# A change to a kernel

A Trainium2 kernel in Tile. Each change is traced through the code before it is run; then its result is given, and at the end why.

## The inputs

From the reference program:

~~~python
kernel_name = 'mk_decoder_postln_d1_seqx_r8_1fca56'
~~~

The reference program's inputs, by name, type and shape:

~~~text
x: float32 [32, 64, 512]
ctx_4096: float32 [32, 64, 512]
L0_attn_freqs_cos: float32 [1, 64]
L0_attn_freqs_sin: float32 [1, 64]
L0_attn_wq: float32 [4096, 512]
L0_attn_wk: float32 [1024, 512]
L0_attn_wv: float32 [1024, 512]
L0_attn_wo: float32 [512, 4096]
L0_attn_k_cache: float32 [128, 32, 8, 128]
L0_attn_v_cache: float32 [128, 32, 8, 128]
L0_attn_block_idx: int32 [16]
L0_xattn_Wq: float32 [512, 4096]
L0_xattn_bq: float32 [4096]
L0_xattn_Wkv: float32 [512, 2048]
L0_xattn_bkv: float32 [2048]
L0_xattn_Wo: float32 [4096, 512]
L0_xattn_bo: float32 [512]
L0_ffn_W: float32 [512, 512]
L0_ffn_b: float32 [512]
L0_ffn_A: float32 [8, 512, 16]
L0_ffn_B: float32 [8, 16, 512]
L0_ffn_p_scores: float32 [8]
~~~

## The kernel

This version passes the check below. Parts that the changes do not touch are left out, as marked.

~~~python
import math
from contextlib import ExitStack
import concourse.bass as bass
import concourse.tile as tile
from concourse import mybir
from concourse.masks import make_identity
from concourse._compat import with_exitstack
F32 = mybir.dt.float32
I32 = mybir.dt.int32
AF = mybir.ActivationFunctionType
ALU = mybir.AluOpType
AX = mybir.AxisListType
PSUM = bass.MemoryType.PSUM
P = 128
DIM = 512
NH, NKV, HD = 32, 8, 128
REP = NH // NKV
NT = 2048
SEQ = 64
TB = 512
NTB = NT // TB
TPB = TB // P
NC = DIM // P
# ... lines 24 to 28 left out
SQ = 32
NQD = P // SQ
NBK = NKEY // SQ
# ... lines 32 to 72 left out
):
# ... lines 74 to 76 left out
    small = ctx.enter_context(tc.tile_pool(name="small", bufs=4))
    big = ctx.enter_context(tc.tile_pool(name="big", bufs=1))
# ... lines 79 to 85 left out
    acc = [act.tile([P, TPB, DIM], F32, tag=f"acc{b}", name=f"acc{b}") for b in range(NTB)]
    xT = []
    rooms = act.tile([P, 2, NC, TB], F32, name="xT")
# ... lines 89 to 92 left out
    def load_features(dst, src, tb, queue=nc.sync):
# ... lines 94 to 105 left out
    def bank(shape, name, tag=None):
        if tag in special:
            v = special[tag]
            return v.rearrange("p (a b) -> p a b", a=shape[1])
        return psum[-1].tile(shape, F32, tag=tag or "ps", name=name)
    def transpose_rows(src, dst, j, name, tag=None, eng=None):
        pt = bank([P, NC, P], name, tag)
        for c in range(NC):
            nc.tensor.transpose(pt[:, c, :], src[:, c * P : (c + 1) * P], ident)
        eng = eng or (nc.vector.tensor_copy if j % 2 else nc.scalar.copy)
        eng(dst[:, :, j * P : (j + 1) * P], pt)
    def transpose_block(tb, name, tags):
        for j in range(TPB):
            transpose_rows(acc[tb][:, j, :], xT[tb], j, f"{name}_{tb}_{j}", tags[j])
    def turn_rows(src, room, j):
        nc.vector.transpose(room[:, :, :, j], src.rearrange("p (b f) -> p b f", f=SQ))
    def move_rows(room, dst):
        blocks = room.rearrange("f (c r) t j -> f r c (t j)", r=NQD)
        for a in range(NQD):
            for r in range(NQD):
                nc.sync.dma_start(
                    out=dst[r * SQ : (r + 1) * SQ, :, a * P : (a + 1) * P],
                    in_=blocks[a * SQ : (a + 1) * SQ, r, :, :],
                )
    def layernorm(tb, name):
        for part in layernorm_parts(tb, name):
            part()
    def layernorm_parts(tb, name, by_act=False):
        a = acc[tb]
        rstd = small.tile([P, TPB], F32, tag="rstd", name=f"rstd_{name}_{tb}")
        mv = small.tile([P, TPB, 2], F32, tag="mv", name=f"mv_{name}_{tb}")
        def stats():
            for j in range(TPB):
                st = small.tile([P, 6], F32, tag="st", name=f"st_{name}_{tb}_{j}")
                nc.vector.bn_stats(st, a[:, j, :])
                nc.vector.bn_aggr(mv[:, j, :], st)
            nc.vector.tensor_scalar_add(rstd, mv[:, :, 1], LN_EPS)
            nc.scalar.activation(rstd, rstd, AF.Sqrt)
        def scale():
            nc.vector.reciprocal(rstd, rstd)
            for j in range(TPB):
                nc.vector.tensor_scalar(
# ... lines 148 to 163 stand in the diff
        nc.vector.bn_stats(st, a)
        mv = small.tile([P, 2], F32, tag="mv1", name=f"mv_{name}_{tb}_{j}")
        nc.vector.bn_aggr(mv, st)
        rstd = small.tile([P, 1], F32, tag="rstd1", name=f"rstd_{name}_{tb}_{j}")
        nc.scalar.activation(rstd, mv[:, 1:2], AF.Sqrt, bias=eps)
        nc.vector.reciprocal(rstd, rstd)
        shift = small.tile([P, 1], F32, tag="shift1", name=f"shift_{name}_{tb}_{j}")
        nc.vector.scalar_tensor_tensor(shift, mv[:, 0:1], -1.0, rstd, ALU.mult, ALU.mult)
        nc.scalar.activation(a, a, AF.Identity, bias=shift, scale=rstd)
    HF = DIM // 2
    def quarter(i, j):
        return slice(2 * i, 2 * i + 2), slice(j * HF, (j + 1) * HF)
# ... lines 176 to 185 left out
    def load_quarter(dst, src, i, j, queue=nc.sync):
        r = slice(i * HF, (i + 1) * HF)
        queue.dma_start(
            out=dst, in_=src[r, j * HF : (j + 1) * HF].rearrange("(c p) n -> p c n", p=P)
        )
    def operands(pre, name):
        if pre == "wq":
            return {i: wqs[:, i - 1, :, :] for i in range(1, 8)}
        return {i: big.tile([P, 2, HF], F32, tag=f"{pre}{i}", name=f"{name}_{i}")
# ... lines 195 to 202 left out
    def load_right(src, name, eng, queue=nc.sync, first=None, held=None):
        w = first or load_right_first(src, name, queue)
        for i in range(3, 8):
            w[i] = big.tile([P, 2, HF], F32, tag=f"wo{i}", name=f"{name}_{i}")
# ... lines 207 to 209 left out
        sums = lambda: right_sums(
            eng, w[1], b12, w[2], w[3], {1: w[5], 2: w[6], 3: w[7], 4: w[4]}
        )
        if held is None:
            sums()
        else:
            held.append(sums)
        return w
    def load_right_first(src, name, queue=nc.sync):
        w = {i: big.tile([P, 2, HF], F32, tag=f"wo{i}", name=f"{name}_{i}") for i in (1, 2)}
# ... lines 220 to 227 left out
    def token_sums(src, name, eng, pool=big, tag="tx"):
        b = {(i, j): src[:, quarter(i, j)[0], quarter(i, j)[1]]
             for i in range(2) for j in range(2)}
        t = {i: txs[:, i - 1, :, :] if tag == "tx" else
             pool.tile([P, 2, HF], F32, tag=f"{tag}{i}", name=f"{name}_{i}")
             for i in range(1, 5)}
        right_sums(eng, b[0, 0], b[0, 1], b[1, 0], b[1, 1], t)
# ... lines 235 to 243 stand in the diff
        if fourth_last:
            nc.gpsimd.tensor_tensor(t[3], a[0, 0], a[1, 0], sub)
        nc.gpsimd.tensor_tensor(t[4], a[0, 1], t[2], sub)
        if not fourth_last:
            nc.gpsimd.tensor_tensor(t[3], a[0, 0], a[1, 0], sub)
        return {1: a[0, 0], 2: a[0, 1], 3: t[4], 4: a[1, 1], 5: t[1], 6: t[2], 7: t[3]}
    class Product:
        def __init__(self, left, right, name, tags):
            self.left, self.right, self.name, self.tags = left, right, name, tags
            self.banks = {}
            self.reads = []
        def read(self):
            while self.reads:
                self.reads.pop(0)()
        def mul(self, b, i, first=False):
            if first:
                self.banks[b] = bank([P, 2, HF], f"{self.name}{b}", self.tags[b])
            for m in range(2):
                for k in range(2):
                    nc.tensor.matmul(
                        self.banks[b][:, m, :], self.left[i][:, k, m * P : (m + 1) * P],
                        self.right[i][:, k, :], start=(first and m + k == 0),
# ... lines 266 to 268 left out
    class Queries(Product):
        def __init__(self, left, right, qT, name, tags, bias=None):
            super().__init__(left, right, name, tags)
# ... lines 272 to 284 left out
        def step(self, i):
# ... lines 286 to 326 left out
    def deep_parts(eng, r, a, b, left):
# ... lines 328 to 330 left out
        first, second = [], []
# ... lines 332 to 345 left out
        if left:
# ... lines 347 to 349 left out
            last = (r21, r22, r12)
        else:
# ... lines 352 to 354 left out
            last = (r21, r12, r22)
# ... lines 356 to 361 left out
    class DeepQueries:
# ... lines 363 to 367 left out
        def read(self):
            while self.reads:
                self.reads.pop(0)()
        def step(self, s, i):
# ... lines 372 to 374 left out
            first = i in (1, 5, 2)
# ... lines 376 to 400 left out
        def post(self, s):
            d, g, add = self.d, nc.gpsimd, ALU.add
            if s == 0:
                d1, d5, d7, d6 = (d[:, k, :, :] for k in range(4))
                g.tensor_tensor(d6, d1, d6, add)
                g.tensor_tensor(d7, d6, d7, add)
                self.final(d7, d5, 1, 1)
                g.tensor_tensor(d5, d6, d5, add)
                return []
            else:
                d1, d5, d7 = (d[:, k, :, :] for k in range(3))
                d2, d4, d3 = (d[:, 4 + k, :, :] for k in range(3))
                self.final(d7, d4, 1, 0)
                self.final(d1, d2, 0, 0)
                self.final(d5, d3, 0, 1)
                return [lambda h=h: self.shift(h) for h in (1, 3, 0, 2)]
# ... lines 417 to 421 left out
        def shift(self, h):
            q = self.qT[:, h, :]
            nc.scalar.activation(q, q, AF.Identity, bias=self.bias[h])
    class Projection(Product):
# ... lines 426 to 433 left out
        def step(self, i):
            assert not self.reads
            if i == 1:
                x = self.mul("x", 1, True)
                self.add(x, 0, 1)
                rest = self.acc[:, 2:, :].rearrange("p m (k n) -> p m k n", k=2)
                self.reads.append(lambda: nc.vector.tensor_tensor(
                    rest, x[:, :, None, :].to_broadcast([P, 2, 2, HF]), rest, ALU.add
                ))
            elif i == 2:
                self.add(self.mul("x", 2), 0, 0)
            elif i == 6:
                self.add(self.mul("y", 6, True), 0, 1)
            elif i == 7:
                self.add(self.mul("y", 7), 1, 1)
            elif i == 4:
                self.add(self.mul("y", 4), 1, 0)
            elif i == 5:
                self.add(self.mul("z", 5, True), 1, 1)
            elif i == 3:
                self.add(self.mul("z", 3), 0, 1)
    class KeysValues(Product):
# ... lines 456 to 458 left out
        def mul(self, b, i, first=False):
# ... lines 460 to 479 left out
        def step(self, i):
# ... lines 481 to 522 left out
    def load_kv_left(gp, pre):
        w, loads, sums = kv_left_parts(gp, pre)
# ... lines 525 to 528 left out
    def keys_values(gp, tb, tiles, tags):
        c = {(i, j): tiles[i][:, j, :, :] for i in range(2) for j in range(2)}
        bias = [bk[:, 2 * gp + i : 2 * gp + i + 1] for i in range(2)]
# ... lines 532 to 536 left out
    later = []
    with ExitStack() as ph:
        kv = ph.enter_context(tc.tile_pool(name="kv", bufs=2))
        kc = ph.enter_context(tc.tile_pool(name="kc", bufs=1))
        psum.append(ph.enter_context(tc.tile_pool(name="sps", bufs=1, space=PSUM)))
        sc = ph.enter_context(tc.tile_pool(name="sc", bufs=2, space=PSUM))
        sb = ph.enter_context(tc.tile_pool(name="sa", bufs=2))
        begin = ExitStack()
        begin.enter_context(tc.manual_schedule(engines={
            mybir.EngineType.PE, mybir.EngineType.DVE, mybir.EngineType.Pool,
            mybir.EngineType.Activation, mybir.EngineType.SP,
        }))
# ... lines 549 to 608 left out
        def rotate(g, t0=0, t1=NKT):
            kn = kn_cur[g][:, t0:t1, :].rearrange("p t (d two) -> p t d two", two=2)
            k4 = kr_cur[g][:, t0:t1, :].rearrange("p t (d two) -> p t d two", two=2)
            shape = [P, t1 - t0, HD // 2]
# ... lines 613 to 657 left out
        units = [(g, tb, h) for g in range(NKV) for tb in range(NTB) for h in range(REP)]
        qTs, Ts, pTs, oTs, pos, ps_ = {}, {}, {}, {}, {}, {}
        def scores(n, i):
            g, tb, h = units[n]
            u = f"{g}_{tb}_{h}_{i}"
            s = sc.tile([P, 2, 512], F32, tag="sc", name=f"s{u}")
# ... lines 664 to 672 left out
            nc.scalar.activation(
                p.rearrange("q (a k) -> q a k", a=2), s[:, :, :HALF], AF.Exp,
                bias=nmax, accum_out=den,
# ... lines 676 to 689 left out
        def turn(n, i):
# ... lines 691 to 693 left out
        def move(n, ranges=range(NQD), queue=nc.sync):
            if n // 2 not in pTs:
                pTs[n // 2] = sb.tile([P, NQD, NPC, P], F32, tag="pT", name=f"pT{n // 2}")
            for r in ranges:
                b0, nb, c0 = MOVES[n % 2][r]
                for a in range(NQD):
                    queue.dma_start(
                        out=pTs[n // 2][r * SQ : (r + 1) * SQ, a, c0 : c0 + nb, :],
                        in_=Ts[n][a * SQ : (a + 1) * SQ, b0 : b0 + nb, :, :].rearrange(
                            "p b t k -> p b (t k)"
                        ),
                    )
# ... lines 706 to 717 left out
        def shared_values(n):
# ... lines 719 to 731 left out
            if h == REP - 1:
                left = output_sums(oTs.pop(b), f"so{g}_{tb}")
                pjs[b] = Projection(left, wo_cur[g], tb, f"w{g}_{tb}", {k: "w" for k in "xyz"})
        wq_cur, wo_cur, tok, qrs, pjs, reads = {}, {}, {}, {}, {}, []
        wo_next = {}
        ORDER = (1, 2, 6, 7, 4, 5, 3)
        N = len(units)
        NB = N // REP
# ... lines 740 to 746 left out
        def q_step(n):
            b = n // REP + 1
            if b < NB:
                if b not in qrs:
                    start_queries(b, {"x": "q", "y": "w" if b == 1 else "q", "z": "q"})
                    qrs[b].todo = list((1, 2, 6, 5, 7, 3, 4) if b == 1 else ORDER)
                    qrs[b].early = b == 1
                i = qrs[b].todo.pop(0)
                qrs[b].step(i)
                reads.append(qrs[b].read)
                if i in (5, 7) and not qrs[b].early and not {5, 7} & set(qrs[b].todo):
                    reads.append(qrs[b].corner)
        def w_step(b):
            if not 0 <= b < NB:
                return
            pj = pjs[b]
# ... lines 763 to 815 left out
        first = qrs[0]
# ... lines 817 to 841 left out
        ph.enter_context(tc.manual_schedule(engines={
            mybir.EngineType.PE, mybir.EngineType.DVE, mybir.EngineType.Activation
        }))
        short = {0, 1, 2, *range(N - REP, N - 1)}
        gathers = {4: 0, 5: 1, 6: 2, 8: 3}
        for n in range(N):
# ... lines 848 to 876 left out
            def step(place):
                if n < REP:
                    i = {(0, 0): 7, (0, 2): 4}.get((n, place))
                    if i:
                        last_products(i)
                        if i == 4:
                            token_sums(xTs[1], "tx1", nc.gpsimd)
                    elif (n, place) in ((0, 1), (0, 3), (1, 0), (1, 1), (1, 2), (2, 0), (2, 2)):
                        q_step(n)
                elif steps[place] == "q":
                    q_step(n)
                elif steps[place] == "w":
                    w_step(b - 2 if h < 2 else b - 1)
                flush()
# ... lines 891 to 924 left out
        room = sb.tile([P, NBK, TPB, SQ], F32, tag="T", name="kvroom")
        room = room.rearrange("p b t k -> p (b t k)")
        tiles = [
            room[:, i * 2 * TB : (i + 1) * 2 * TB].rearrange("p (j s n) -> p j s n", j=2, s=2)
            for i in range(2)
        ]
# ... lines 931 to 936 left out
        spare = sc.tile([P, 2, 512], F32, tag="sc", name="kvbank")
# ... lines 938 to 948 left out
        pj = pjs[NB - 1]
        pj.tags = {"x": "w", "y": "po0", "z": "q"}
# ... lines 951 to 962 left out
    with ExitStack() as ph:
        cb = ph.enter_context(tc.tile_pool(name="cb", bufs=1))
# ... lines 965 to 971 left out
        flat = "p a b c -> p (a b c)"
# ... lines 973 to 981 left out
        d_in = cb.tile([P, 7, 4, P], F32, name="d_in")
        kv_room = cb.tile([P, 2, 2, 2, HF], F32, name="kv_room")
        raw0 = kv_room.rearrange("p a b c n -> p (a b c n)").rearrange("p (c n) -> p c n", c=NC)
# ... lines 985 to 989 left out
        def weight_parts(r=raw):
            return deep_parts(nc.gpsimd, r, wl[0], wl[1], True)
        def token_parts(tb, r):
            parts = deep_parts(nc.gpsimd, r, tl[0], tl[1], False)
            for i in range(2):
                parts[i].append(
                    lambda i=i: nc.gpsimd.dma_start(out=tl_all[tb][i], in_=tl[i])
                )
            return parts
        def run(todo, count=None):
            for _ in range(len(todo) if count is None else min(count, len(todo))):
                todo.pop(0)()
        def deep_queries(n, tags):
            g, tb = divmod(n, NTB)
            qTs[n] = big.tile([P, REP, TB], F32, tag="qT", name=f"qTx{g}_{tb}", bufs=2)
            bias = [bq[:, hh : hh + 1] for hh in range(g * REP, (g + 1) * REP)]
            d = d_in if n < 2 or n % 2 else d_2
            return DeepQueries(wl, tl, d, qTs[n], bias, f"qx{g}_{tb}", tags)
        units = [(g, tb) for g in range(NKV) for tb in range(NTB)]
        qTs, kvs, ss, Ts, pTs, oTs, pjs = {}, {}, {}, {}, {}, {}, {}
        def next_operands(n, s):
            if n < len(units):
                nc.sync.dma_start(out=tl[s], in_=tl_all[n % NTB][s])
        def load_kv(n):
            g, tb = units[n]
            kvs[n] = kv_room[:, n % 2, :, :, :]
            nc.sync.dma_start(out=kvs[n], in_=kv_all[g][tb])
        held = []
        def load_xo(g):
# ... lines 1019 to 1030 stand in the diff
            kvw[1], loads, left_ready = kv_left_parts(1, "wo")
            run(loads)
            def add_bias(tb, j):
                for a in (acc[tb][:, j, :], acc[tb][:, j + 1, :]):
                    nc.vector.tensor_tensor(a, a, bo, ALU.add)
            def context_sums(tb):
                encR[tb] = token_sums(encT[tb], f"te{tb}", nc.gpsimd, ke, f"te{tb}_")
            def all_parts(lists):
                for part in lists:
                    run(part)
            pairs = [(gp, tb) for gp in range(NKV // 2) for tb in range(NTB)][1:]
# ... lines 1042 to 1067 stand in the diff
                for s in range(2):
                    for group in ((1, 5), (6, 2), (7,), (3, 4)):
                        for i in group:
# ... lines 1071 to 1077 stand in the diff
            step = 0
            for k, (gp, tb) in enumerate(pairs):
                tiles = [ke.tile([P, 2, 2, HF], F32, tag=f"c{i}", name=f"c{gp}_{tb}_{i}", bufs=2)
                         for i in range(2)]
                pr = keys_values(gp, tb, tiles, {z: f"{z}{k % 2}" for z in "xyz"})
                q = queries(tb - 2, 1 - k % 2) if gp == 3 and tb >= 2 else None
                if q:
                    next(q)
                for i in KV_ORDER:
                    pr.step(i)
                    pr.read()
# ... lines 1089 to 1094 stand in the diff
                    context_sums(3)
                    left_ready()
                if tb == NTB - 1 and gp < 2:
# ... lines 1098 to 1111 stand in the diff
        NPR = TPB // 2
        XYZ = {k: f"w{k}" for k in "xyz"}
        QS = [{"x": "qx", "z": "qz", "w": "qy"}, {"x": "qy", "z": "qz", "w": "qx"}]
        def scores(n):
            for pr in range(2):
                g, tb = units[n]
                s = sc.tile([P, 2 * REP, SEQ], F32, tag="sc", name=f"sx{g}_{tb}_{pr}")
                for i in range(2):
                    for h in range(REP):
                        for b in range(2):
                            c0 = i * P + b * SEQ
                            nc.tensor.matmul(
                                s[b * SEQ : (b + 1) * SEQ, i * REP + h, :],
                                qTs[n][:, h, pr * HF + c0 : pr * HF + c0 + SEQ],
                                kvs[n][:, pr, 0, c0 : c0 + SEQ], start=True, stop=True,
                            )
                ss[n, pr] = s
        def largest(n, pr):
            mxs[pr] = small.tile([P, 2 * REP], F32, tag="mx", name=f"mx{n}_{pr}")
            nc.vector.tensor_reduce(mxs[pr], ss[n, pr], AX.X, ALU.max)
        def exponentials(n, pr):
# ... lines 1133 to 1139 stand in the diff
            dens[pr] = den = small.tile([P, 2 * REP], F32, tag="xden", name=f"denx{n}_{pr}")
            nc.vector.tensor_reduce(den, es[pr], AX.X, ALU.add)
            nc.vector.reciprocal(den, den)
        def weights(n, pr):
            e, den = es[pr], dens[pr]
            for k in range(2 * REP):
                nc.scalar.activation(e[:, k, :], e[:, k, :], AF.Copy, scale=den[:, k : k + 1])
        def turn(n, pr):
            g, tb = units[n]
            if pr == 0:
                Ts[n] = sb.tile([P, 2, TPB * REP, SQ], F32, tag="T", name=f"Tx{g}_{tb}", bufs=1)
            nc.vector.transpose(
                Ts[n][:, :, pr * 2 * REP : (pr + 1) * 2 * REP, :].rearrange("p k r j -> p r k j"),
                es[pr].rearrange("p r (k i) -> p r k i", i=SQ),
            )
        def move(n):
            g, tb = units[n]
            T = Ts.pop(n)
            pT = sb.tile([P, 2, TPB * REP * SQ], F32, tag="pT", name=f"pTx{g}_{tb}", bufs=1)
            for b in range(2):
                for k in range(2):
                    for a in range(2):
                        o, i = b * SEQ + k * SQ, b * SEQ + a * SQ
                        nc.sync.dma_start(
                            out=pT[o : o + SQ, a, :],
                            in_=T[i : i + SQ, k, :, :].rearrange("p r j -> p (r j)"),
                        )
# ... lines 1167 to 1173 stand in the diff
                for b in range(2):
                    name = f"pox{g}_{tb}_{pr}_{b}"
                    po[pr, b] = bank([P, 2, REP * SEQ], name, ("qy", "wz", "wx", "wy")[2 * pr + b])
                for i in range(2):
                    for b in range(2):
                        r = slice(b * SEQ, (b + 1) * SEQ)
                        t = 2 * pr + i
                        nc.tensor.matmul(
                            po[pr, b][:, i, :].rearrange("d (h a j) -> d h a j", h=REP, a=2),
                            kvs[n][r, pr, 1, i * HD : (i + 1) * HD],
# ... lines 1184 to 1188 left out
            bias = bv[:, g : g + 1]
            for pr in range(2):
                for j in range(2):
                    for b in range(2):
                        for i in range(2):
                            dst = o5[j][:, 2 * pr + i, b, :, :, :]
                            src = po[pr, b][:, i, j * HF // 2 : (j + 1) * HF // 2].rearrange(
                                "d (h k q) -> d h k q", h=2, q=TPB
                            )
                            if b == 0:
                                nc.scalar.activation(dst, src, AF.Identity, bias=bias)
                            else:
# ... lines 1201 to 1207 stand in the diff
        def projected(n):
# ... lines 1209 to 1233 stand in the diff
            nc.sync.dma_start(out=wf, in_=wT.rearrange("(c p) n -> p c n", p=P))
            af = wlb[:, NC * DIM : NC * (DIM + P)].rearrange("p (c n) -> p c n", c=NC)
            nc.sync.dma_start(out=af, in_=fa.rearrange("(c p) n -> p c n", p=P))
            bm = tlb[:, :DIM]
            nc.sync.dma_start(out=bm, in_=fbm)
            nc.gpsimd.dma_start(out=bz, in_=fb.partition_broadcast(P))
            for e in range(NE):
                nc.gpsimd.dma_start(
                    out=pe[e * RANK : (e + 1) * RANK, :],
# ... lines 1243 to 1251 stand in the diff
                )
# ... lines 1253 to 1271 stand in the diff
                nc.scalar.activation(sqm, pm, AF.Square, accum_out=nrm[:, 1:2])
                z = sb.tile([P, DIM], F32, tag="en", name=f"z{u}", bufs=3)
                nc.vector.tensor_tensor(z, pz, bz, ALU.add)
                sqz = sb.tile([P, DIM], F32, tag="en", name=f"sqz{u}", bufs=3)
                nc.scalar.activation(sqz, z, AF.Square, scale=CLAMP, accum_out=nrm[:, 0:1])
                nc.gpsimd.tensor_tensor(a, a, z, ALU.add)
                nc.scalar.activation(nrm, nrm, AF.Sqrt)
                gam = small.tile([P, 1], F32, tag="gam", name=f"gam{u}")
                nc.vector.tensor_scalar_add(gam, nrm[:, 1:2], NORM_EPS)
                nc.vector.reciprocal(gam, gam)
                nc.vector.tensor_scalar(gam, gam, nrm[:, 0:1], 1.0, ALU.mult, ALU.min)
# ... lines 1283 to 1439 stand in the diff
    from concourse.bass_utils import run_bass_kernel_spmd
    g = {k: np.asarray(a) for k, a in inputs.items()}
    laid = {
        "x": g["x"].reshape(NT, DIM),
        "xT": g["x"].reshape(NTB, P, TPB, DIM).transpose(3, 0, 2, 1).reshape(DIM, NT),
        "encT": g["ctx_4096"].reshape(NT, DIM).T,
# ... lines 1446 to 1453 left out
        "k_cache": g["L0_attn_k_cache"].reshape(NBLK * BLOCK, NKV * HD),
        "v_cache": g["L0_attn_v_cache"].reshape(NBLK * BLOCK, NKV * HD),
# ... lines 1456 to 1459 left out
        "xbk": g["L0_xattn_bkv"][: NKV * HD].reshape(NKV, HD).T,
        "xbv": g["L0_xattn_bkv"][NKV * HD :].reshape(NKV, HD).T,
# ... lines 1462 to 1465 left out
        "fa": g["L0_ffn_A"].transpose(1, 0, 2).reshape(DIM, NE * RANK),
        "fbm": g["L0_ffn_B"].reshape(NE * RANK, DIM),
# ... lines 1468 to 1472 left out
    for name, a in laid.items():
        a = np.ascontiguousarray(a)
        arrays[f"in_{name}"] = a
        args.append(
            nc.dram_tensor(f"in_{name}", a.shape, mybir.dt.from_np(a.dtype), kind="ExternalInput").ap()
        )
    args.append(nc.dram_tensor("out_0", (NT, DIM), F32, kind="ExternalOutput").ap())
# ... lines 1480 to 1483 left out
~~~

## The check

Each version is built for the chip and then run in the instruction-level simulator with its race detector on. The run must end, and the outputs must be finite and agree with the reference within bounds. A version can fail by a data race, a semaphore race, a deadlock, NaN or inf, wrong values, a read of memory that it has not written, or a refusal by the build. The simulator fills memory that was never written with NaN and refuses most reads of bytes that still belong to an earlier tile. Tile gives a tile its slot at its first write; tiles of one tag take their slots in the order in which the code first writes them, while other ready work may be reordered; a deadlock over slots is found when the kernel is built.

## Change 1, to the kernel above

~~~diff
--- before.py
+++ after.py
@@ -148,16 +148,18 @@
                     a[:, j, :], a[:, j, :], mv[:, j, 0:1], rstd[:, j : j + 1],
                     ALU.subtract, ALU.mult,
                 )
-        def scale_by_act():
+        shift = small.tile([P, TPB], F32, tag="shift", name=f"shift_{name}_{tb}")
+        def head():
             nc.vector.reciprocal(rstd, rstd)
-            shift = small.tile([P, TPB], F32, tag="shift", name=f"shift_{name}_{tb}")
             nc.vector.scalar_tensor_tensor(shift, mv[:, :, 0], -1.0, rstd, ALU.mult, ALU.mult)
-            for j in range(TPB):
-                nc.scalar.activation(
-                    a[:, j, :], a[:, j, :], AF.Identity, bias=shift[:, j : j + 1],
-                    scale=rstd[:, j : j + 1],
-                )
-        return stats, scale_by_act if by_act else scale
+        def piece(j):
+            nc.scalar.activation(
+                a[:, j, :], a[:, j, :], AF.Identity, bias=shift[:, j : j + 1],
+                scale=rstd[:, j : j + 1],
+            )
+        if by_act:
+            return stats, [head, *(lambda j=j: piece(j) for j in range(TPB))]
+        return stats, scale
     def layernorm_tile(tb, j, name):
         a = acc[tb][:, j, :]
         st = small.tile([P, 6], F32, tag="st", name=f"st_{name}_{tb}_{j}")
@@ -235,9 +237,10 @@
         return {1: b[0, 0], 2: b[1, 0], 3: b[1, 1], 4: t[4], 5: t[1], 6: t[2], 7: t[3]}
     def output_tiles(name):
         return [big.tile([P, 2, TB], F32, tag=f"oT{j}", name=f"{name}_{j}") for j in range(2)]
-    def output_sums(o, name, fourth_last=True):
+    def output_sums(o, name, fourth_last=True, t=None):
         a = {(i, j): o[j][:, :, i * HF : (i + 1) * HF] for i in range(2) for j in range(2)}
-        t = {i: big.tile([P, 2, HF], F32, tag=f"so{i}", name=f"{name}_{i}") for i in range(1, 5)}
+        t = t or {i: big.tile([P, 2, HF], F32, tag=f"so{i}", name=f"{name}_{i}")
+                  for i in range(1, 5)}
         sub = ALU.subtract
         nc.gpsimd.tensor_tensor(t[1], a[1, 0], a[1, 1], ALU.add)
         nc.gpsimd.tensor_tensor(t[2], t[1], a[0, 0], sub)
@@ -1019,12 +1022,15 @@
             wo_cur[g] = load_right(
                 xwo[g * REP * HD : (g + 1) * REP * HD, :], f"xwo{g}", nc.gpsimd, held=held
             )
+        units_order = ExitStack()
+        units_order.enter_context(tc.manual_schedule(engines={
+            mybir.EngineType.PE, mybir.EngineType.Pool, mybir.EngineType.DVE,
+            mybir.EngineType.Activation,
+        }))
+        shifts = []
         with ExitStack() as st:
             ke = st.enter_context(tc.tile_pool(name="ke", bufs=1))
             psum.append(st.enter_context(tc.tile_pool(name="kps", bufs=1, space=PSUM)))
-            st.enter_context(tc.manual_schedule(engines={
-                mybir.EngineType.PE, mybir.EngineType.DVE, mybir.EngineType.Pool
-            }))
             for tb in range(2, NTB):
                 encT[tb] = ke.tile([P, NC, TB], F32, tag=f"encT{tb}", name=f"encT{tb}")
                 load_features(encT[tb], encT_in, tb)
@@ -1042,26 +1048,34 @@
             room = d_in.rearrange(flat)[:, : NC * TB].rearrange(
                 "p (b k j) -> p b k j", b=DIM // SQ, k=SQ
             )
-            fill = {}
+            fill, scaling = {}, {}
             def place(step, todo, long=False):
                 while step in fill or long and step % 7 not in (1, 3, 6):
                     step += 1
                 fill[step] = [todo]
                 return step + 1
             for k, tb in enumerate((1, 2, 3, 0)):
-                stats, scale = layernorm_parts(tb, "a", by_act=True)
+                stats, (head, *pieces) = layernorm_parts(tb, "a", by_act=True)
                 i = place(17 * k, stats, True)
-                i = place(i + 1, scale) + 1
-                for j in range(TPB):
-                    i = place(i, lambda tb=tb, j=j: turn_rows(acc[tb][:, j, :], room, j))
-                fill[i - 1].append(lambda: move_rows(room, raw0))
-                fill.setdefault(i + 5, []).append(
-                    lambda tb=tb: all_parts(token_parts(tb, raw0))
-                )
+                i = place(i, head)
+                j = 0
+                while j < TPB:
+                    while i % 7 not in (2, 5):
+                        i += 1
+                    scaling.setdefault(i, []).extend(pieces[j : j + 2])
+                    for jj in (j, j + 1):
+                        last = place(
+                            i + 1 + jj - j, lambda tb=tb, j=jj: turn_rows(acc[tb][:, j, :], room, j)
+                        ) - 1
+                    i, j = i + 1, j + 2
+                fill[last].append(lambda: move_rows(room, raw0))
+                i = last + 7
+                while i % 7 not in (2, 5):
+                    i += 1
+                scaling.setdefault(i, []).append(lambda tb=tb: all_parts(token_parts(tb, raw0)))
+                i = last + 1
                 for j in (0, 2):
-                    while i in fill:
-                        i += 1
-                    fill[i] = [lambda tb=tb, j=j: add_bias(tb, j)]
+                    i = place(i, lambda tb=tb, j=j: add_bias(tb, j))
             def queries(n, p):
                 x, y, z = (f"{b}{p}" for b in "xyz")
                 q = deep_queries(n, [{"x": x, "z": z, "w": y}, {"x": y, "z": z, "w": x}])
@@ -1071,7 +1085,7 @@
                             q.step(s, i)
                             q.read()
                         if i == 4:
-                            run(q.post(s))
+                            shifts.extend(q.post(s))
                             next_operands(n + 1, s)
                         yield
             context_sums(2)
@@ -1089,6 +1103,12 @@
                     if q:
                         next(q, None)
                     run(fill.pop(step, []))
+                    run(scaling.pop(step, []))
+                    if gp == 3 and tb == 3 and i == 5:
+                        run(shifts)
+                    if gp == 3 and tb == 0 and i == 2:
+                        run(first)
+                        run(second)
                     step += 1
                 store_kv(gp, tb, tiles)
                 if (gp, tb) == (0, 1):
@@ -1098,14 +1118,15 @@
                     kvw[gp + 2] = load_kv_left(gp + 2, ("wq", "wo")[gp])
                 if tb == NTB - 1 and gp == 2:
                     load_xq(0, raw0)
-                    all_parts(weight_parts(raw0))
+                    first, second = weight_parts(raw0)
                 if gp == 3 and tb == 2:
                     load_xq(1)
                     for n in range(2):
                         load_kv(n)
-            assert not fill
+            assert not fill and not scaling
             psum.pop()
         sb = ph.enter_context(tc.tile_pool(name="xa", bufs=2))
+        exps = [sb.tile([P, 2 * REP, SEQ], F32, name=f"exps{i}", bufs=1) for i in range(2)]
         d_2 = sb.tile([P, 7, 4, P], F32, name="d_2", bufs=1)
         psum.append(ph.enter_context(tc.tile_pool(name="xps", bufs=1, space=PSUM)))
         sc = ph.enter_context(tc.tile_pool(name="xsc", bufs=2, space=PSUM))
@@ -1133,7 +1154,7 @@
             g, tb = units[n]
             s = ss.pop((n, pr))
             shape = [P, 2 * REP, SEQ]
-            es[pr] = e = sb.tile(shape, F32, tag="e", name=f"ex{g}_{tb}_{pr}")
+            es[pr] = e = exps[pr]
             nc.vector.tensor_tensor(e, s, mxs[pr][:, :, None].to_broadcast(shape), ALU.subtract)
             nc.scalar.activation(e, e, AF.Exp, scale=SCALE)
         def denominators(n, pr):
@@ -1167,7 +1188,14 @@
             pTs[n] = pT
         def attend(n):
             g, tb = units[n]
-            oTs[n] = output_tiles(f"oTx{g}_{tb}")
+            sums = None
+            if n == LAST:
+                oTs[n] = [d_in.rearrange(flat)[:, j * 2 * TB : (j + 1) * 2 * TB].rearrange(
+                    "p (i n) -> p i n", i=2) for j in range(2)]
+                sums = {i: d_2.rearrange(flat)[:, i * TB - TB : i * TB].rearrange(
+                    "p (k n) -> p k n", k=2) for i in range(1, 5)}
+            else:
+                oTs[n] = output_tiles(f"oTx{g}_{tb}")
             o5 = [o.rearrange("d h (q t b k) -> d t b h k q", t=TPB, b=2, q=TPB) for o in oTs[n]]
             po = {}
             for pr in range(2):
@@ -1201,7 +1229,7 @@
                                 nc.vector.tensor_scalar(dst, src, bias, None, ALU.add)
             if 0 < n < N - 1:
                 load_kv(n + 1)
-            left = output_sums(oTs.pop(n), f"sox{g}_{tb}", False)
+            left = output_sums(oTs.pop(n), f"sox{g}_{tb}", False, sums)
             run(held)
             pjs[n] = Projection(left, wo_cur[g], tb, f"wx{g}_{tb}", XYZ)
             del pTs[n], kvs[n]
@@ -1209,25 +1237,15 @@
             g, tb = units[n]
             del pjs[n]
             if g == NKV - 1:
-                stats, scale = layernorm_parts(tb, "x", by_act=True)
-                due.append(stats)
-                scales.append(scale)
+                norms[tb] = layernorm_parts(tb, "x", by_act=True)
                 xT.append((raw, wqs.rearrange(flat)[:, : NC * TB].rearrange(
                     "p (c n) -> p c n", c=NC), rooms[:, 0, :, :], rooms[:, 1, :, :])[tb])
-                if tb < 2:
-                    later.append(lambda: turn_block(tb))
-                else:
-                    later.append(lambda: transpose_block(tb, "x2", FREE))
-        def turn_block(tb):
+        def turn_parts(tb):
             room = sb.tile([P, DIM // SQ, SQ, TPB], F32, tag="room", name=f"room2_{tb}", bufs=1)
-            for j in range(TPB):
-                turns.append(lambda j=j: turn_rows(acc[tb][:, j, :], room, j))
-            turns.append(lambda: move_rows(room, xT[tb]))
-        def a_turn():
-            if turns:
-                turns.pop(0)()
-                if len(turns) == 1:
-                    turns.pop(0)()
+            parts = [lambda j=j: turn_rows(acc[tb][:, j, :], room, j) for j in range(TPB)]
+            return parts, lambda: move_rows(room, xT[tb])
+        def transpose_tile(tb, j, tag):
+            return lambda: transpose_rows(acc[tb][:, j, :], xT[tb], j, f"x2_{tb}_{j}", tag)
         def load_ffn():
             wlb, tlb = (t[1].rearrange("p j i n -> p (j i n)") for t in (wl, tl))
             wf = wlb[:, : NC * DIM].rearrange("p (c n) -> p c n", c=NC)
@@ -1243,9 +1261,13 @@
                     in_=fp[e : e + 1].partition_broadcast(RANK),
                 )
             ffn_w.extend((wf, af, bm))
-        def feed_forward(tb, between=None):
+        def feed_forward(tb, ptag, ztags, mtags, between={}):
             wf, af, bm = ffn_w
-            pu = sc.tile([P, TB], F32, tag="sc", name=f"pu{tb}")
+            def any_bank(n, tag, name):
+                if tag == "sc":
+                    return sc.tile([P, n], F32, tag="sc", name=name)
+                return bank([P, n], name, tag)
+            pu = any_bank(TB, ptag, f"pu{tb}")
             for c in range(NC):
                 nc.tensor.matmul(
                     pu, af[:, c, :], xT[tb][:, c, :], start=(c == 0), stop=(c == NC - 1)
@@ -1253,19 +1275,18 @@
             uT = sb.tile([P, TB], F32, tag="uT", name=f"uT{tb}")
             nc.vector.tensor_scalar(uT, pu, pe, None, ALU.mult)
             for i in range(TPB):
-                if between and i == TPB - 1:
-                    between()
+                run(between.get(i, []))
                 u = f"{tb}_{i}"
                 cols = slice(i, None, TPB) if tb < 2 else slice(i * P, (i + 1) * P)
                 a = acc[tb][:, i, :]
-                pz = bank([P, DIM], f"pz{u}", (("qx", "qz") * 2 if tb < 2 else FREE)[i])
-                pm = (sc.tile([P, DIM], F32, tag="sc", name=f"pm{u}") if tb < 2 or i % 2 else
-                      bank([P, DIM], f"pm{u}", ("qy", "wz")[i // 2]))
+                pz = any_bank(DIM, ztags[i], f"pz{u}")
+                pm = any_bank(DIM, mtags[i], f"pm{u}")
+                late = (0, TPB - 1) if tb < 2 else (0,)
                 for c in range(NC):
                     nc.tensor.matmul(
                         pz, xT[tb][:, c, cols], wf[:, c, :], start=(c == 0), stop=(c == NC - 1)
                     )
-                    if c == (NC - 1 if i == 0 else 1):
+                    if c == (NC - 1 if i in late else 1):
                         nc.tensor.matmul(pm, uT[:, cols], bm, start=True, stop=True)
                 nrm = small.tile([P, 2], F32, tag="nrm", name=f"nrm{u}")
                 sqm = sb.tile([P, DIM], F32, tag="en", name=f"sqm{u}", bufs=3)
@@ -1283,157 +1304,175 @@
                 nc.vector.scalar_tensor_tensor(a, pm, gam, a, ALU.mult, ALU.add)
                 layernorm_tile(tb, i, "f")
                 nc.sync.dma_start(out=rows(out, tb)[:, i, :], in_=a)
-        FREE = ("qx", "qz", "wx", "wy")
-        ffn_w, turns = [], []
+        ffn_w, norms = [], {}
         N = len(units)
         load_kv(0)
-        units_order = ExitStack()
-        units_order.enter_context(tc.manual_schedule(engines={
-            mybir.EngineType.PE, mybir.EngineType.Pool, mybir.EngineType.DVE,
-            mybir.EngineType.Activation,
-        }))
         def parts(n, *made):
             for part, pr in made:
-                if n < N:
-                    part(n, pr)
-        due, prep, shifts = [], [], []
-        mxs, es, dens, scales = {}, {}, {}, []
+                part(n, pr)
+        prep = []
+        mxs, es, dens = {}, {}, {}
         LAST = N - 1
-        SKIP = N - NTB - 2
-        for n in range(N + 1):
-            if n == LAST:
-                units_order.close()
-                ph.enter_context(tc.manual_schedule(
-                    engines={mybir.EngineType.PE, mybir.EngineType.Pool}
-                ))
-            m = n + 2 if n < SKIP else n + 1 if SKIP < n < LAST else None
-            if m:
-                qn = deep_queries(m, QS if n else [QS[0], {"x": "wx", "z": "wz", "w": "wy"}])
+        def w(n, *products):
+            for i in products:
+                pjs[n].step(i)
+                pjs[n].read()
+                if i == products[-1] and i == 4:
+                    projected(n)
+        for n in range(LAST - 1):
+            m = n + 2
+            qn = deep_queries(m, QS if n else [QS[0], {"x": "wx", "z": "wz", "w": "wy"}])
             def q_step(s, *products):
-                for i in products if m else ():
+                for i in products:
                     qn.step(s, i)
                     qn.read()
             def q_sums(s):
-                if not m:
-                    return
                 if s:
                     own = qn.post(s)
-                    if m == n + 1:
-                        shifts.extend(own)
                     run(shifts)
-                    if m > n + 1:
-                        shifts.extend(own)
+                    shifts.extend(own)
                 else:
                     qn.post(s)
                 next_operands(m + 1, s)
                 if prep:
                     run(prep.pop(0))
-            def w(i):
-                if n == 0:
-                    return
-                pj = pjs[n - 1]
-                pj.step(i)
-                pj.reads.pop(0)()
-                if i == 4:
-                    projected(n - 1)
-            def w_rest():
-                if n:
-                    pjs[n - 1].read()
-            if n > 1:
-                attend(n - 1)
-            if n == N:
-                run(scales)
-                run(later)
-                feed_forward(1)
-            elif n != 1:
-                scores(n)
-            parts(n, (largest, 0), (largest, 1))
-            q_step(0, 1)
             if n == 0:
+                scores(0)
+                parts(n, (largest, 0), (largest, 1))
+                q_step(0, 1)
                 load_xo(0)
                 run(held)
-            parts(n, (exponentials, 0), (exponentials, 1))
-            if n == LAST:
-                load_ffn()
-                norm = [*due, *scales, *later]
-                due, scales, later = [], [], []
-            if n == 0:
+                parts(n, (exponentials, 0), (exponentials, 1))
                 q_step(0, 5, 6)
                 parts(n, (denominators, 0), (denominators, 1))
                 q_step(0, 2, 7)
                 parts(n, (weights, 0))
+                q_step(0, 3, 4)
+                parts(n, (weights, 1))
+                q_sums(0)
                 q_step(1, 1, 5)
-                parts(n, (weights, 1))
-                q_step(0, 3, 4)
-                q_sums(0)
                 parts(n, (turn, 0), (turn, 1))
                 move(n)
+                run(shifts)
                 q_step(1, 6, 2, 7)
                 scores(1)
                 q_step(1, 4, 3)
                 q_sums(1)
                 continue
-            if m and m % NTB == NTB - 1 and m // NTB + 1 < NKV:
+            if n > 1:
+                attend(n - 1)
+                scores(n)
+            parts(n, (largest, 0), (largest, 1))
+            q_step(0, 1)
+            parts(n, (exponentials, 0), (exponentials, 1))
+            if m % NTB == NTB - 1 and m // NTB + 1 < NKV:
                 prep[:] = weight_parts()
             q_step(0, 5, 6)
             parts(n, (denominators, 0), (denominators, 1))
             q_step(0, 2, 7)
             parts(n, (weights, 0))
-            if not m:
-                run(shifts)
             if n == 1:
-                attend(0)
                 q_step(0, 3, 4)
                 q_sums(0)
-                q_step(1, 1, 5)
-                w(1)
-                w_rest()
-                q_step(1, 6)
+                attend(0)
+                q_step(1, 1, 5, 6)
+                parts(n, (weights, 1), (turn, 0))
+                q_step(1, 2)
+                w(0, 1)
+                q_step(1, 7, 4)
+                parts(n, (turn, 1))
+                move(n)
+                q_step(1, 3)
+                q_sums(1)
+                w(0, 2, 6, 5, 7, 3, 4)
             else:
-                w(1)
+                pjs[n - 1].step(1)
+                pjs[n - 1].reads.pop(0)()
                 q_step(0, 3)
-                w_rest()
+                pjs[n - 1].read()
                 q_step(0, 4)
                 q_sums(0)
                 q_step(1, 1, 5)
-            parts(n, (weights, 1), (turn, 0))
-            w(2)
-            parts(n, (turn, 1))
-            if n < N:
+                parts(n, (weights, 1), (turn, 0))
+                w(n - 1, 2)
+                parts(n, (turn, 1))
                 move(n)
-            if n < LAST:
-                run(due)
-            if n > 1:
-                q_step(1, 6)
-            q_step(1, 2, 7)
-            w(6)
-            q_step(1, 3, 4)
-            q_sums(1)
-            if n < LAST:
-                run(scales)
-                run(later)
-            w(5)
-            a_turn()
-            w(7)
-            a_turn()
-            w(3)
-            a_turn()
-            w(4)
-            a_turn()
-            if n < N and units[n][1] == 0:
+                if n == LAST - 2:
+                    q_step(1, 6)
+                    w(n - 1, 6, 5, 7, 3, 4)
+                    norms[0][0]()
+                    q_step(1, 2, 7, 3, 4)
+                    q_sums(1)
+                else:
+                    q_step(1, 6, 2, 7)
+                    w(n - 1, 6)
+                    q_step(1, 3, 4)
+                    q_sums(1)
+                    w(n - 1, 5, 7, 3, 4)
+            if units[n][1] == 0:
                 load_xo(units[n][0])
-            if m and m % NTB == 0 and 1 < m // NTB + 1 < NKV:
+            if m % NTB == 0 and 1 < m // NTB + 1 < NKV:
                 load_xq(m // NTB + 1)
-            if n == LAST:
-                run(norm)
-                while turns:
-                    a_turn()
-                run(due)
-                feed_forward(0)
-        run(due)
-        scales.pop(0)()
-        feed_forward(2, later.pop(0))
-        feed_forward(3)
+        n = LAST - 1
+        attend(n - 1)
+        load_ffn()
+        scores(n)
+        head, *pieces = norms[0][1]
+        head()
+        run(pieces)
+        parts(n, (largest, 0), (largest, 1))
+        w(n - 1, 1)
+        parts(n, (exponentials, 0), (exponentials, 1))
+        turns, moves = turn_parts(0)
+        run(turns, 2)
+        w(n - 1, 5)
+        run(turns)
+        moves()
+        parts(n, (denominators, 0), (denominators, 1))
+        w(n - 1, 6)
+        run(shifts)
+        parts(n, (weights, 0))
+        w(n - 1, 3)
+        parts(n, (weights, 1), (turn, 0))
+        w(n - 1, 7)
+        parts(n, (turn, 1))
+        move(n)
+        w(n - 1, 2, 4)
+        units_order.close()
+        ph.enter_context(tc.manual_schedule(
+            engines={mybir.EngineType.PE, mybir.EngineType.Pool}
+        ))
+        def norm(tb, turned):
+            stats, scale = norms[tb]
+            stats()
+            run(scale)
+            if turned:
+                turns, moves = turn_parts(tb)
+                run(turns)
+                moves()
+        norm(1, True)
+        ZT = ("qx", "qz", "qx", "qz")
+        feed_forward(0, "sc", ZT, ("sc", "sc", "sc", "qy"), {3: [lambda: attend(LAST - 1)]})
+        n = LAST
+        scores(n)
+        for part in (largest, exponentials, denominators, weights, turn):
+            parts(n, (part, 0), (part, 1))
+        move(n)
+        feed_forward(1, "wx", ZT, ("wy", "sc", "sc", "sc"), {3: [lambda: attend(LAST)]})
+        w(LAST - 1, 1, 5, 6, 3, 7, 2, 4)
+        norm(2, False)
+        pjs[LAST].tags = {"x": "qx", "y": "qy", "z": "qz"}
+        turned = [transpose_tile(2, j, ("wx", "wy", "wz", "qz")[j]) for j in range(TPB)]
+        w(LAST, 1, 5, 6, 3, 7)
+        run(turned, 2)
+        w(LAST, 2)
+        run(turned)
+        w(LAST, 4)
+        norm(3, False)
+        feed_forward(2, "sc", ("wx", "wz", "wx", "wz"), ("sc",) * TPB, {
+            3: [transpose_tile(3, j, ("qx", "qz", "wy", "qy")[j]) for j in range(TPB)]
+        })
+        feed_forward(3, "sc", ("qx", "qz", "wx", "wz"), ("sc",) * TPB)
 def kernel(**inputs):
     import numpy as np
     import concourse.bacc as bacc
~~~

### Trace

1. The hunks, in order.
- `layernorm_parts`: `shift` is created up front, and the ACT form returns `[head, piece0..3]`.
- `output_sums`: takes optional `t`.
- `units_order` now opens before `ke`, and adds ACT to the manual order there; `shifts` is created there.
- The encoder-phase plan gets a second dict, `scaling`. It touches `room` (`d_in`), `raw0` (`kv_room`), `acc`, `tl`.
- `queries` collects shifts. Shifts and `first`/`second` run at fixed steps.
- `exps`: two fixed [P, 8, 64] tiles replace tag "e".
- `attend(LAST)` puts outputs in `d_in` and sums in `d_2`.
- The tail (`turn_parts`, `transpose_tile`, `feed_forward`, main loop) is rewritten, with banks qx..wz and "sc".

2. Is every LN part planned, and in order? `pairs` has 15 entries and the seven products give steps 0..104.
- tb=1: `place(0, stats, True)` lands on 1 and head on 2. Pieces 0,1 are at scaling 5 and turns at 6, 7. Pieces 2,3 are at 9, turns at 10, 11, and `move_rows` at 11. Then i = 18 becomes 19 for the token parts; bias is at 12, 13.
- tb=2: stats 17, head 18, pieces 19, turns 20, 21, pieces 23, turns 24, 25, move 25, tokens 33 (32 % 7 = 4), bias 26, 27.
- tb=3: stats 34, head 35, pieces 37, turns 38, 39, pieces 40, turns 41, 42, tokens 51, bias 43, 44.
- tb=0: stats 52, head 53, pieces 54, turns 55, 56, pieces 58, turns 59, 60, tokens 68, bias 61, 62.

Every scale precedes its turn and every turn its bias. Both dicts empty by 68, so `assert not fill and not scaling` holds.

3. Can `raw0` be overwritten before its token sums? Moves are at 11, 25, 42, 60 and reads at 19, 33, 51, 68, so they alternate. At step 19 the token parts of tb=1 come before the pieces of tb=2 in the same list, on different buffers. `load_xq(0, raw0)` comes after pair (2,3), whose last step is 76. The next reader is `run(first)`, `run(second)` in pair (3,0), steps 77..83. `load_kv(n)` overwrites this room only after pair (3,2). The lambda binds `j=jj`, so turns use their own row. Order holds.

4. Do the query operands survive? The last token parts are for tb=0, so `tl` holds unit 0 when `queries(0, ..)` starts in pair (3,2); `wl` was filled in pair (3,0). `queries` yields eight times: one `next` before the loop and seven inside, so `post(1)` of unit 0 ends with pair (3,2). Its four shifts run in pair (3,3) at `i == 5`, before `scores(0)`. Unit 1's shifts are left for `run(shifts)` after `move(n)` in n=0, before `scores(1)`. In n=0, `q_sums(1)` then holds unit 2's shifts, run in n=1 before `scores(2)`. A middle trip, n=15: unit 16's shifts run and unit 17's are stored. The last loop trip n=29 stores unit 31's, which run in n=30, before `scores(31)`. Closed.

5. Does `qT`, two slots, block? Unit n+2 is written after `scores(n)` in every trip: n=0 has scores first, n=1 has them in trip 0, n=29 at its head. The old slot's last reader is always ahead in program order.

6. Could ACT in program order deadlock in the encoder phase? Sqrt precedes the DVE head, head precedes pieces, and pieces precede turns. Shifts follow the Pool sums. No ACT instruction precedes its producer in the trace. `units_order` spans the closing of `ke` and the opening of `xa`; the lines show ordering only, and the pool accesses remain tracked. Nothing visible makes a cycle.

7. Do `exps[0]` and `exps[1]` share a single slot? Each has `bufs=1` and its own name, `exps0` and `exps1`, and no tag. If a shared default tag were taken from the list's variable, the second first-write would wait for a tile used to the end. Explicitly named untagged tiles such as `d_in` already appear, but the printed lines do not decide this default for a list comprehension. With distinct names the footprint equals the old two-slot tag "e". Reuse across n is ordered: `turn` reads before `exponentials` rewrites in the trace, and tile tracking covers the DVE steps as well as the ACT steps. This stays a small residual risk.

8. Are the product orders legal? In `Projection`, x needs 1 then 2; y needs 6, 7, 4; z needs 5, 3, with reads of running sums. The new orders `1, 5, 6, 3, 7, 2, 4` and `1 .. 2, 6, 5, 7, 3, 4` keep each chain. Each chain has its own bank, so another chain's opening `start` cannot clear it. The Trainium skill's PSUM page says such a clear covers the whole 2 KiB bank, so separate banks matter. `w` reads after each step, satisfying `assert not self.reads`; `projected` fires because 4 ends each final list.

9. Does `attend(LAST)` write live bytes? Unit 31 uses `d_in` as d (31 is odd), finished in n=29; unit 30 used `d_2` in n=28. `d_in` holds 3584 floats; outputs need 2 x 1024 = 2048. Sums need 4 x 512 = 2048 in `d_2`. The rearranges give [P, 2, 512] and [P, 2, 256], the old shapes. Thus unit 30's `oT`/`so` tiles stay intact until `w(LAST - 1, ..)`, after unit 31 is attended.

10. Tail loads. `load_ffn()` in n=30 overwrites `wl[1]`, `tl[1]`; unit 31's products ended in n=29 and `next_operands(32)` does nothing. `attend(30)` loads kv of 31 into room 1, whose unit 29 was attended earlier, and `scores(31)` follows. `raw` as `xT[0]` is free: the last weights, g=7, were consumed at m=27.

11. PSUM slots with PE in order.
- FF0: pu sc; pz qx, qz, qx; then `attend(30)` on qy, wz, wx, wy; then pz qz, pm qy.
- `scores(31)` takes two sc, released by its exponentials.
- FF1: pu wx, pm wy, then sc. `attend(31)` comes before i=3; it needs `move(31)`, already traced.
- `w(30)` takes wx, wy, wz after those reads.
- Unit 31 uses qx, qy, qz. Block-2 transposes use wx, wy, then wz, qz; qz's last product, 3, has been read.
- FF2's i=3 transposes use qx, qz, wy, qy, after product 4.

Every predecessor's reader is traced before the successor's first PE write. Unequal engines after `units_order.close()` cannot change this per-tag order. Transpose outputs are 512 fp32, one bank.

12. LN of the tail. `norms[0]` exists after product 4 of unit 28, and its stats run next. n=30 applies head and pieces before turns. `norm(1)`, `norm(2)`, `norm(3)` each come after their projection's product 4. `xT` is appended 0, 1, 2, 3 in that order. For tb<2 the columns stride by TPB, matching `move_rows`; for tb 2, 3 they are contiguous, matching transposes.

13. Forecast: no fault was met. The riskiest new access is `attend(LAST)` into `d_in` and `d_2`, closed by `d = d_in if n < 2 or n % 2 else d_2` with unit 31 finished in n=29. The leftover doubts are the default tag of `exps` and pools closing inside a manual order, neither shown to fail.

Verdict before the run: it passes the check (chance of passing: 77 in 100).

### Result

The version passed the check. It also gave the right result on a Trainium2 chip.

## Why change 1 passed

A near version deadlocked:

~~~text
DeadlockException: Deadlock detected!
Tile oTx7_3_0_22150 (needed by I-22164, InstActivation from kernel.py::1219) is waiting for a slot of tag 'oT0' of pool 'big' (bufs=1); all of that tag's slots are held by oTx7_2_0_21900.
Tile wx7_2x_22220 (needed by I-22221, InstMatmult from kernel.py::265) is waiting for a slot of tag 'wx' of pool 'xps' (bufs=1); all of that tag's slots are held by pox7_3_1_0_22158.
If the tiles on a line above must be live at the same time, raise bufs= for their tag or give some of them another tag.
  line 1511, in kernel: with tile.TileContext(nc) as tc:
~~~

From that version to this one:

~~~diff
--- before.py
+++ after.py
@@ -238,7 +238,8 @@
     def output_tiles(name):
         return [big.tile([P, 2, TB], F32, tag=f"oT{j}", name=f"{name}_{j}") for j in range(2)]
-    def output_sums(o, name, fourth_last=True):
+    def output_sums(o, name, fourth_last=True, t=None):
         a = {(i, j): o[j][:, :, i * HF : (i + 1) * HF] for i in range(2) for j in range(2)}
-        t = {i: big.tile([P, 2, HF], F32, tag=f"so{i}", name=f"{name}_{i}") for i in range(1, 5)}
+        t = t or {i: big.tile([P, 2, HF], F32, tag=f"so{i}", name=f"{name}_{i}")
+                  for i in range(1, 5)}
         sub = ALU.subtract
         nc.gpsimd.tensor_tensor(t[1], a[1, 0], a[1, 1], ALU.add)
@@ -1188,5 +1189,12 @@
         def attend(n):
             g, tb = units[n]
-            oTs[n] = output_tiles(f"oTx{g}_{tb}")
+            sums = None
+            if n == LAST:
+                oTs[n] = [d_in.rearrange(flat)[:, j * 2 * TB : (j + 1) * 2 * TB].rearrange(
+                    "p (i n) -> p i n", i=2) for j in range(2)]
+                sums = {i: d_2.rearrange(flat)[:, i * TB - TB : i * TB].rearrange(
+                    "p (k n) -> p k n", k=2) for i in range(1, 5)}
+            else:
+                oTs[n] = output_tiles(f"oTx{g}_{tb}")
             o5 = [o.rearrange("d h (q t b k) -> d t b h k q", t=TPB, b=2, q=TPB) for o in oTs[n]]
             po = {}
@@ -1222,5 +1230,5 @@
             if 0 < n < N - 1:
                 load_kv(n + 1)
-            left = output_sums(oTs.pop(n), f"sox{g}_{tb}", False)
+            left = output_sums(oTs.pop(n), f"sox{g}_{tb}", False, sums)
             run(held)
             pjs[n] = Projection(left, wo_cur[g], tb, f"wx{g}_{tb}", XYZ)
~~~

The easiest break is in `feed_forward(1, ..., {3: [lambda: attend(LAST)]})`, which puts unit 31's attention before `w(LAST - 1, ...)`, unit 30's projection.

In the near version both units take tag `oT0` of pool `big`, `bufs=1`. `oTx7_3_0` waits for `oTx7_2_0`. That tile is an operand of unit 30's products, so it is released only after they run. Their first bank, `wx7_2x`, waits for tag `wx`, held by `pox7_3_1_0`: in `("qy", "wz", "wx", "wy")[2 * pr + b]`, pr=1 and b=0 give `wx`. That bank is freed only when its rows are copied into unit 31's output tiles, so the cycle closes. The message names both waits; the closing reads come from the code.

The passing version cuts the first edge. Under `if n == LAST:` the outputs are views of `d_in` (2048 of 3584 floats) and the sums are views of `d_2` (2048), which need no `oT` or `so` slot. Both rooms are free: units 31 and 30 finished with them in trips 29 and 28. The copies can then run, `wx` is freed and unit 30's products proceed. The `so` tags would also make unit 31's sums wait for unit 30's products, but the copies that free `wx` do not need those sums, so the printed lines show no loop through `so` alone; the message does not name them (not run alone).

Rule: a one-slot tag is free only after its tile's last access, read or write. The message shows such slots still held; which reads come last is taken from the code.

The trace in hindsight. Step 9 decided it: unit 30's tiles "stay intact until `w(LAST - 1, ..)`, after unit 31 is attended", and the views fit. It treats this as live bytes and never derives the slot cycle; step 11 checked the PSUM tags without joining them to `oT0`. Recounted: the plan of step 2, the 3584 and 2048 floats, the trips 28 and 29, and the bank lists all hold.

Step 2's "seven products" rests on `KV_ORDER`, whose definition is left out, and step 8's chains on the part of `Projection` that is printed. The pass settles for the build step 6's pools closing inside a manual order, and shows that the `exps` naming of step 7 causes no failure in this kernel.

To carry over. When a change starts one unit's attention before the previous unit's projection, follow the one-slot SBUF tags together with the one-slot PSUM tags, and look for a loop in which each is freed only by work waiting on the other.
